# A change to a kernel

A Trainium2 kernel in raw Bass. Each change is traced through the code before it is run; then its result is given, and at the end why.

## The inputs

From the reference program:

~~~python
kernel_name = 'mk_gnn_ffn_d4_gnn_r8_32a928'
~~~

The reference program's inputs, by name, type and shape:

~~~text
x: float32 [256, 768]
src: int32 [4096]
dst: int32 [4096]
edge_type_3: int32 [4096]
L0_gnn_query_embs: float32 [8, 64, 768]
L0_gnn_W_rel1: float32 [3, 768, 768]
L0_gnn_W_root1: float32 [768, 768]
L0_gnn_b1: float32 [768]
L0_gnn_W_rel2: float32 [3, 768, 768]
L0_gnn_W_root2: float32 [768, 768]
L0_gnn_b2: float32 [768]
L0_gnn_Wg: float32 [768, 1536]
L0_gnn_bg: float32 [768]
L0_gnn_Wq: float32 [768, 1536]
L0_gnn_bq: float32 [768]
L0_ffn_g1: float32 [768]
L0_ffn_b1: float32 [768]
L0_ffn_g2: float32 [768]
L0_ffn_b2: float32 [768]
L0_ffn_Wr: float32 [768]
L0_ffn_br: float32 []
L0_ffn_Wq: float32 [768, 768]
L0_ffn_bq: float32 [768]
L0_ffn_Wk: float32 [768, 768]
L0_ffn_bk: float32 [768]
L0_ffn_Wv: float32 [768, 768]
L0_ffn_bv: float32 [768]
L0_ffn_Wo: float32 [768, 768]
L0_ffn_bo: float32 [768]
L0_ffn_Wm: float32 [768, 768]
L0_ffn_bm: float32 [768]
L0_ffn_W1: float32 [768, 384]
L0_ffn_bf1: float32 [384]
L0_ffn_W2: float32 [384, 768]
L0_ffn_bf2: float32 [768]
L1_gnn_W1: float32 [768, 1024]
L1_gnn_a_src1: float32 [4, 256]
L1_gnn_a_dst1: float32 [4, 256]
L1_gnn_b1: float32 [1024]
L1_gnn_g1: float32 [1024]
L1_gnn_be1: float32 [1024]
L1_gnn_Wr1: float32 [768, 1024]
L1_gnn_br1: float32 [1024]
L1_gnn_W2: float32 [1024, 768]
L1_gnn_a_src2: float32 [1, 768]
L1_gnn_a_dst2: float32 [1, 768]
L1_gnn_b2: float32 [768]
L1_gnn_g2: float32 [768]
L1_gnn_be2: float32 [768]
L1_gnn_Wr2: float32 [1024, 768]
L1_gnn_br2: float32 [768]
L1_ffn_Wr: float32 [8, 768]
L1_ffn_Wi: float32 [8, 384, 768]
L1_ffn_bi: float32 [8, 384]
L1_ffn_Wo: float32 [8, 768, 384]
L1_ffn_bo: float32 [8, 768]
L2_gnn_W1: float32 [1024, 768]
L2_gnn_att_src1: float32 [8, 128]
L2_gnn_att_dst1: float32 [8, 128]
L2_gnn_b1: float32 [1024]
L2_gnn_W2: float32 [768, 1024]
L2_gnn_att_src2: float32 [1, 768]
L2_gnn_att_dst2: float32 [1, 768]
L2_gnn_b2: float32 [768]
L2_ffn_gate_w: float32 [8, 768]
L2_ffn_gate_b: float32 [8]
L2_ffn_W1: float32 [8, 768, 768]
L2_ffn_B1: float32 [8, 768]
L2_ffn_W3: float32 [8, 768, 768]
L2_ffn_B3: float32 [8, 768]
L2_ffn_W2: float32 [8, 384, 768]
L2_ffn_B2: float32 [8, 768]
L2_ffn_Ws1: float32 [768, 768]
L2_ffn_Bs1: float32 [768]
L2_ffn_Ws3: float32 [768, 768]
L2_ffn_Bs3: float32 [768]
L2_ffn_Ws2: float32 [384, 768]
L2_ffn_Bs2: float32 [768]
L3_gnn_W: float32 [64, 64]
L3_gnn_attn_l: float32 [1, 12, 64]
L3_gnn_attn_r: float32 [1, 12, 64]
L3_gnn_W_res: float32 [64, 64]
L3_ffn_W_qkv: float32 [2304, 768]
L3_ffn_b_qkv: float32 [2304]
L3_ffn_W_gate: float32 [8, 768]
L3_ffn_b_gate: float32 [8]
L3_ffn_A: float32 [8, 16, 768]
L3_ffn_B_lora: float32 [8, 2304, 16]
L3_ffn_W_proj: float32 [768, 768]
L3_ffn_b_proj: float32 [768]
~~~

## The kernel

This version passes the check below. Parts that the changes do not touch are left out, as marked.

~~~python
from contextlib import ExitStack
import concourse.bass as bass
from concourse import mybir
P = 128
F32 = mybir.dt.float32
BF16 = mybir.dt.bfloat16
FR = mybir.dt.float32r
I32 = mybir.dt.int32
I16 = mybir.dt.int16
ALU = mybir.AluOpType
ACT = mybir.ActivationFunctionType
AX = mybir.AxisListType
N = 256
D = 768
# ... lines 15 to 87 left out
class Sem:
# ... lines 89 to 93 left out
    def also(self, *name):
        if name:
            assert self.point.get(name, self.count) == self.count, name
            self.point[name] = self.count
        return self.handle, self.step
# ... lines 99 to 104 left out
class Port:
# ... lines 106 to 109 left out
    def wait_ge(self, sem, *name):
        assert name or sem is self.own
        if isinstance(self.e, Tally):
            return
        value = sem.point[name] if name else sem.count
        if value > self.seen.get(id(sem), 0):
            self.e.wait_ge(sem.handle, value)
            self.seen[id(sem)] = value
def build(nc, dr, out, qgr):
    ctx = ExitStack()
    with ctx:
# ... lines 121 to 124 left out
        PS = ctx.enter_context(nc.psum_tensor("PS", [P, 4096], F32))
# ... lines 126 to 131 left out
        X = sb("X", 1536)
        XN = sb("XN", 1536)
# ... lines 134 to 142 left out
        with nc.sbuf_tensor("pad", [P, 8192], F32), nc.sbuf_tensor("AS", [P, 3072], FR) as AS, \
                nc.sbuf_tensor("XS", [P, 3072], FR) as XS, nc.sbuf_tensor("GS", [P, 3072], FR) as GS:
# ... lines 145 to 150 left out
        pe, act, vec, pool = newsem("pe_done"), newsem("act_done"), newsem("vec_done"), newsem("pool_done")
# ... lines 152 to 154 left out
        x_in, cols_in, edges_in, query_in, lora_in, stored = (newsem(n, 16) for n in (
# ... lines 156 to 159 left out
        sems = [pe, act, vec, pool, hi, lo, log, *landed, *rowin, x_in, cols_in, edges_in, query_in, lora_in, stored,
                pick_in, qg_out, *gin, *qin]
        T, A, V, G, L = Port(pe), Port(act), Port(vec), Port(pool), Port()
        x3 = X[:, :].rearrange("p (m f) -> p m f", m=2)
        xn3 = XN[:, :].rearrange("p (m f) -> p m f", m=2)
        XT = XTt[:, :].rearrange("p (k n) -> p k n", k=KT)
        AhT = AhTt[:, :].rearrange("p (r k n) -> p r k n", r=3, k=2)
        L3, L13 = (t[:, :].rearrange("p (m s) -> p m s", m=2) for t in (LOGS, LOGS1))
        ASv, XSv, GSv = (v[:, :].rearrange("p (a k n) -> p a k n", a=2, k=6) for v in (AS, XS, GS))
        HSv = HS[:, :].rearrange("p (a k n) -> p a k n", a=2, k=8)
        GH = [GS[:, 1536 * i:1536 * (i + 1)].rearrange("p (a k n) -> p a k n", a=2, k=3) for i in range(2)]
        def col(name, i=0, n=None):
            a, w = COLS[name]
            return cp[:, a + i:a + i + (w - i if n is None else n)]
# ... lines 174 to 177 left out
        def sm(name, n):
            if name not in smalls:
                at = sum(k for _, k in smalls.values())
                assert at + n <= 2560
                smalls[name] = (at, n)
            at, k = smalls[name]
            assert k == n, name
            return SM[:, at:at + n]
        def sm2(name, n):
            return sm(name, 2 * n).rearrange("p (m e) -> p m e", m=2)
# ... lines 188 to 199 left out
        turn = [0]
        def bank_at(i, name, *free):
            for sem, *point in held.get(i, ()):
                T.wait_ge(sem, *point)
            held[i] = free
            bank_of[name] = i
            return banks[i]
        def bank(name, *free):
            turn[0] += 1
            return bank_at((turn[0] - 1) % 8, name, *free)
        def ps(*name):
            return banks[bank_of[name]]
# ... lines 212 to 230 left out
        def feed_vec(upto):
            for i in range(V.fed, upto):
                if TILES[i].low == "V":
                    V.wait_ge(hi, "w", i)
                    V.e.tensor_tensor(w_lo(i), w_raw(i), w_hi(i), ALU.subtract).then_inc(*lo("w", i))
            V.fed = max(V.fed, upto)
        def feed_pool(upto):
            for i in range(G.fed, upto):
                if TILES[i].low == "G":
                    G.wait_ge(hi, "w", i)
                    G.e.tensor_tensor(w_lo(i), w_raw(i), w_hi(i), ALU.subtract).then_inc(*log("w", i))
            G.fed = max(G.fed, upto)
        def load_units(upto):
            for u in range(L.fed, len(UNITS)):
# ... lines 245 to 247 left out
                src = dr[name] if index is None else dr[name][index]
# ... lines 249 to 251 left out
                L.e.dma_start(raw[u % NRAW][:, 0:w], src[:, j * UNIT:j * UNIT + w]).then_inc(*landed[u % NRAW](u))
# ... lines 253 to 259 left out
        def load_row(name, width, free=None, parts=None):
            if free is not None:
                L.wait_ge(*free)
# ... lines 263 to 279 left out
        def tr(o, i):
            n = i.shape[0]
            return T.e.transpose(o, i, ident[0:n, 0:n])
# ... lines 283 to 288 left out
        def pe_gemm_T(name, t0, f0, f1, xs, free, before=None, more=None, at_=None):
# ... lines 290 to 302 left out
        def pe_gemm_N(name, t0, kt, nn, xs, free, before=None, more=None, wide=512, c0=0):
# ... lines 304 to 330 left out
        def pe_lin8(name, t0, us, free, before, at_, between=None):
            for u in us:
                bs = [bank_at(at_[u][m], (name, u, m), free(u, m)) for m in range(2)]
                for k in range(8):
# ... lines 335 to 341 left out
                    for m in range(2):
                        ms = slice(m * P, (m + 1) * P)
                        ins = mm(bs[m][:, 0:256], three_N(wh, wl, (HSv[:, 0, k, ms], HSv[:, 1, k, ms])), k == 0, k == 7)
                        if k == 7:
                            ins.then_inc(*pe(name, u, m))
                            if m and j == 2:
                                pe.also("w", i)
                        elif m and j == 2:
                            ins.then_inc(*pe("w", i))
        def pe_to_T(name, src, kt, before, free, at_=None):
            if at_ is None:
                bs = [bank((name, 2 * j), *free(2 * j)) for j in range(kt // 2)]
            else:
                bs = [bank_at(at_[j], (name, 2 * j), *free(2 * j)) for j in range(kt // 2)]
            for m in range(2):
                before(m)
                for k in range(kt):
                    h = (k % 2) * 256
                    ins = tr(bs[k // 2][:, h + m * P:h + (m + 1) * P], src[:, m, k * P:(k + 1) * P])
                    if m and k % 2:
                        ins.then_inc(*pe(name, k - 1))
        def warm(name, n):
            b = bank(("warm", name), (pe, "warm", name))
            T.wait_ge(cols_in, "cols")
# ... lines 366 to 368 left out
        def two(b):
            return b[:, :].rearrange("p (k n) -> p k n", k=2)
        def fetch(name, f):
            A.wait_ge(vec, "tiny")
            A.e.activation(sm("fetch" + name, 1), sm("tiny", 1), f).then_inc(*act())
# ... lines 374 to 377 left out
        def act_upper(h, src, *name):
            A.e.activation(h, src, ACT.Copy).then_inc(*act("upper", *name))
        def vec_lower(l, src, h, *name):
            V.wait_ge(act, "upper", *name)
            V.e.tensor_tensor(l, src, h, ALU.subtract).then_inc(*vec("lower", *name))
        def act_gemm(t0, n, evac=None, f0=0):
            for f in range(f0, n):
                feed_act(ahead(t0 + f))
                if evac is not None:
                    A.wait_ge(pe, "w", t0 + f)
                    evac(f)
        def vec_gemm(t0, n, evac=None, f0=0):
            for f in range(f0, n):
                feed_vec(ahead(t0 + f))
                if evac is not None:
                    V.wait_ge(pe, "w", t0 + f)
                    evac(f)
        def act_gemm_N(name, t0, kt, nn, evac=None):
            for j, c in enumerate(range(0, nn, 256)):
                feed_act(ahead(t0 + j * (2 if kt == 6 else 1)))
                if evac is not None and (c % 512 or c + 256 >= nn):
                    for m in range(2):
                        evac(name, m, c - c % 512, c + 256)
        def vec_gemm_N(name, t0, kt, nn, evac):
            for j, c in enumerate(range(0, nn, 256)):
                feed_vec(ahead(t0 + j * (2 if kt == 6 else 1)))
# ... lines 404 to 410 left out
        def vec_stats(name, src, F, before):
            half = F // 2
            for m in range(2):
                before(m)
                for c in range(2):
                    V.e.bn_stats(sm((name, "st", m), 12)[:, 6 * c:6 * c + 6],
                                 src[:, m, c * half:(c + 1) * half]).then_inc(*vec())
        def xstat(name, m, c0, c1):
            V.wait_ge(vec)
            for c in range(c0 // 256, c1 // 256):
                V.e.bn_stats(sm((name, "st", m), 18)[:, 6 * c:6 * c + 6], x3[:, m, 256 * c:256 * (c + 1)]).then_inc(*vec())
        def vec_moments(name, n):
            ag, rs = sm2((name, "ag"), 2), sm((name, "rs"), 2)
            V.wait_ge(vec)
            for m in range(2):
                V.e.bn_aggr(ag[:, m, :], sm((name, "st", m), n)).then_inc(*vec(name, "moments", m))
            V.wait_ge(act, name, "sqrt")
            V.e.reciprocal(rs, rs).then_inc(*vec())
            V.wait_ge(vec)
        def act_sqrt(name, then=None):
            fetch(name, ACT.Sqrt)
            A.wait_ge(vec, name, "moments", 1)
            A.wait_ge(cols_in, "cols")
            A.e.activation(sm((name, "rs"), 2), sm2((name, "ag"), 2)[:, :, 1], ACT.Sqrt,
                           bias=col("eps")).then_inc(*act(name, "sqrt"))
            if then is not None:
                fetch(name + "then", then)
        def vec_norm(name, src, dst, F):
            ag, rs = sm2((name, "ag"), 2), sm((name, "rs"), 2)
            for m in range(2):
                V.e.tensor_scalar(dst[:, m, 0:F], src[:, m, 0:F], ag[:, m, 0:1], rs[:, m:m + 1],
                                  ALU.subtract, ALU.mult).then_inc(*vec(name, m))
        def vec_ln(name, src, dst, F, stats=None):
            if stats is not None:
# ... lines 445 to 450 stand in the diff
        dcode = wk(16832, a=32)
        NB = 10
        oh = [wk(at, a=512).bitcast(BF16) for at in (*range(3072, 6144, 512), *range(14592, 16640, 512))]
        zero = AhTt[:, 0:128].bitcast(BF16)
        qT = wk(0, k=6, n=512)
        qh, ql = (v[:, :].rearrange("p (k n) -> p k n", k=6) for v in (AS, XS))
        qgf = wk(14336, m=4, f=768)
        qgs = QS[:, :].rearrange("p (a m f) -> p a m f", a=2, m=4)
        Cr = wk(6144, r=3, m=2, n=256)
        Cj = wk(6144, j=6, n=256)
        Cn = wk(7680, n=512)
        Cn3 = Cn.rearrange("p (m s) -> p m s", m=2)
        gq = FIRST["gq"]
        def adj_sync():
# ... lines 465 to 469 left out
            L.e.dma_start(x3, dr["x"].rearrange("(m p) f -> p m f", p=P)).then_inc(*x_in("x"))
            L.e.dma_start(XN[:, 0:1024], dr["pick"]).then_inc(*pick_in("pick"))
            L.e.dma_start(cp[:, :], dr["cols"]).then_inc(*cols_in("cols"))
# ... lines 473 to 480 left out
            qg_out.also("qg")
        def adj_pe():
            b = bank_at(7, ("wake",), (pe, "wake"))
# ... lines 484 to 487 left out
            acc = [bank_at(j, ("acc", j), (act, "Cr", j)) for j in range(6)]
# ... lines 489 to 496 left out
            def queries(c, i0):
                i = gq + c // 128
                bs = [bank_at(i0 + j, ("qg", c, j), (vec, "qgf", c, j)) for j in range(2)]
# ... lines 500 to 510 left out
                for j in (i, i + 1):
                    pe.also("w", j)
# ... lines 513 to 517 left out
            T.wait_ge(cols_in, "cols")
            for r in range(3):
                b = bank_at(2 + r, ("ah", r), (vec if r == 1 else act, "ah", r))
                for k in range(2):
                    for m in range(2):
                        ins = tr(b[:, k * 256 + m * P:k * 256 + (m + 1) * P], Cr[:, r, m, k * P:(k + 1) * P])
                ins.then_inc(*pe("ah", r))
            pe_to_T("xT0", xn3, KT, lambda m: T.wait_ge(vec, "ln0", m),
                    lambda k: [(act if k == 2 else vec, "xT0", k)], (5, 6, 7))
            queries(512, 0)
            turn[0] = 2
        def adj_act():
            feed_act(gq + 2)
            A.wait_ge(query_in, "queries")
            for k in range(6):
                act_upper(qh[:, k, :], qT[:, k, :], "q", k)
# ... lines 534 to 537 left out
            act_sqrt("ln0")
# ... lines 539 to 541 left out
            def queries(c):
                for j in range(2):
                    A.wait_ge(vec, "qgf", c, j)
                    act_upper(qgs[:, 0, 2 * j:2 * j + 2, c:c + 256], qgf[:, 2 * j:2 * j + 2, c:c + 256], "qg", c, j)
# ... lines 546 to 553 left out
        def adj_vec():
            V.e.memset(AhTt[:, 0:128], 0.0).then_inc(*vec("zero"))
            V.e.memset(sm("eps2", 1), 1e-10).then_inc(*vec())
            V.e.memset(sm("tiny", 1), 1.0).then_inc(*vec("tiny"))
# ... lines 558 to 560 left out
            V.e.scalar_tensor_tensor(out=dcode, in0=ef[:, 64:96], scalar=256.0, in1=ef[:, 32:64],
                                     op0=ALU.mult, op1=ALU.add).then_inc(*vec())
# ... lines 563 to 576 left out
            vec_ln("ln0", x3, xn3, D, lambda m: V.wait_ge(x_in, "x"))
# ... lines 578 to 588 left out
            V.e.reciprocal(cnt, cnt).then_inc(*vec())
            V.wait_ge(vec)
            V.e.tensor_tensor(Cj, Cj, cnt.unsqueeze(2).broadcast_to((P, 6, 256)), ALU.mult).then_inc(*vec("Cj"))
# ... lines 592 to 634 left out
        def rgcn_pe(n):
            def aggregate(r, f):
# ... lines 637 to 643 left out
                ins.then_inc(*pe("ag" + n, r, f))
# ... lines 645 to 665 left out
            products(t0 + 6, bs, False, False, as_at, lambda k: T.wait_ge(vec, "lower", "ag" + n, 0, k - k % 2))
            for f in range(0, 6, 2):
                aggregate(2, f)
            products(t0 + 12, bs, False, False, gs_at, lambda k: T.wait_ge(vec, "lower", "ag" + n, 1, k - k % 2))
            products(t0 + 18, bs, False, True, xs_at, lambda k: T.wait_ge(vec, "lower", "ag" + n, 2, k - k % 2))
# ... lines 671 to 675 left out
        def rgcn_act(n):
            t0 = FIRST["root" + n]
            def x_in_(k):
                src = XT if n == "1" else hT
# ... lines 680 to 685 left out
            def aggregate(r, f):
                A.wait_ge(pe, "ag" + n, r, f)
                if n == "1" and r == 1:
                    A.wait_ge(vec, "lower", "qg", 512, 1)
                act_upper(pair_of(AG_IN[r], 0, f), two(ps("ag" + n, r, f)), "ag" + n, r, f)
# ... lines 691 to 708 left out
            for f in range(6):
# ... lines 710 to 715 left out
                A.e.activation(hT[:, f, :], ps("hid" + n, f // 2)[:, (f % 2) * 256:(f % 2) * 256 + 256], ACT.Relu,
                               bias=col("g0b" + n, f, 1)).then_inc(*act("hid" + n, f))
# ... lines 718 to 720 left out
        def rgcn_vec(n):
            t0 = FIRST["root" + n]
            def x_in_(k):
                src = XT if n == "1" else hT
                vec_lower(pair_of(XSv, 1, k), src[:, k:k + 2, :], pair_of(XSv, 0, k), "x" + n, k)
            def aggregate(r, f):
                vec_lower(pair_of(AG_IN[r], 1, f), two(ps("ag" + n, r, f)), pair_of(AG_IN[r], 0, f), "ag" + n, r, f)
# ... lines 728 to 905 left out
        def gate_vec(n):
# ... lines 907 to 924 left out
            def weigh(p, q):
# ... lines 926 to 928 left out
                V.e.tensor_tensor(SG[p % NSG][:, q // 2, 0:1024], SP[q], GQ[p // 4 % 2][:, 0:1024],
                                  ALU.mult).then_inc(*vec("prod" + n, p, q))
# ... lines 931 to 957 left out
            for c in range(0, 6, 2):
                V.wait_ge(act, "tanh" + n, c)
                V.e.tensor_tensor(tq[:, c:c + 2, :], tq[:, c:c + 2, :], hT[:, c:c + 2, :],
                                  ALU.subtract).then_inc(*vec())
            for f in range(6):
# ... lines 963 to 972 left out
                V.e.tensor_tensor(tq[:, f, :], tq[:, f, :], aT[:, f, :], ALU.mult).then_inc(*vec())
# ... lines 974 to 980 left out
        def gate_pool(n):
            qq_ = FIRST["qq" + n]
            for p in range(NPR):
# ... lines 984 to 986 left out
                G.e.tensor_tensor(s, s, GQ[p // 4 % 2][:, 1024:1536].unsqueeze(1).broadcast_to((P, 2, 512)),
                                  ALU.mult).then_inc(*pool("prod" + n, p, 1))
# ... lines 989 to 1034 left out
        def logs_counts():
            G.wait_ge(vec, "Cn")
            G.wait_ge(pe, "ah", 2)
            G.wait_ge(cols_in, "cols")
            G.e.tensor_scalar(LOGS[:, :], Cn, 0.0, BIG, ALU.is_equal, ALU.mult).then_inc(*pool())
# ... lines 1040 to 1043 left out
            for m in range(2):
                G.e.tensor_tensor(LE3[:, m, :], L3[:, m, m * P:(m + 1) * P], off, ALU.mult).then_inc(*pool())
# ... lines 1046 to 1077 left out
        def pair_pe(a, qTv, kTv, vv, free):
# ... lines 1079 to 1087 left out
            def spread(i):
                b = bank_at(7, (n + "rb", i), (act, n + "rb", i))
                T.wait_ge(vec, n + "rs", i)
# ... lines 1091 to 1114 left out
        def pair_exp(a, i):
# ... lines 1116 to 1119 left out
            for h in range(2):
                bv = ps(n + "sc", i, h).rearrange("p (m n) -> p m n", m=2)
                for m in range(2):
                    A.e.activation(a.E[i % 2][:, h, m, :], bv[:, m, :], ACT.Exp, bias=a.least[i % 2][:, 2 * h + m:2 * h + m + 1],
                                   scale=-1.0, accum_out=a.rs[i % 2][:, m, h:h + 1]).then_inc(*act(n + "E", i, h, m))
# ... lines 1125 to 1151 left out
        def pair_vec(a, keep=None):
            n = a.name
            def ctx(i):
# ... lines 1155 to 1158 left out
                V.e.tensor_tensor(a.CT[i % 2], ps(n + "cx", i)[:, 0:256], a.RB[i % 2], ALU.mult).then_inc(*vec(n + "ctx", i))
            def lower(i):
                vec_lower(XSv[:, 1, i, :], a.CT[i % 2], XSv[:, 0, i, :], n + "ctx", i)
            for i in range(6):
                r = a.rs[i % 2]
                V.wait_ge(act, n + "E", i, 1, 1)
                V.e.reciprocal(r, r).then_inc(*vec())
                if keep is not None:
                    V.wait_ge(vec)
                    V.e.tensor_tensor(r, r, keep.broadcast_to((P, 2, 2)), ALU.mult).then_inc(*vec())
# ... lines 1169 to 1203 left out
        def l0ffn_pe():
# ... lines 1205 to 1209 left out
            mm(zb[:, 0:256], [(col("f0Wr", k, 1).broadcast_to((P, P)), nT[:, k, :]) for k in range(6)]).then_inc(*pe("z0"))
# ... lines 1211 to 1269 left out
            pe_to_T("nT1", xn3, KT, lambda m: T.wait_ge(vec, "f0c", m), lambda k: [(vec if k == 2 else act, "nT1", k)])
# ... lines 1271 to 1274 left out
        def affine_act(name, g, be, after=None):
# ... lines 1276 to 1289 left out
        def affine_vec(name, g, be, after=None):
# ... lines 1291 to 1299 left out
        def l0ffn_act():
# ... lines 1301 to 1305 left out
            A.e.activation(sm(("f0b", "rs"), 2), sm2(("f0a", "ag"), 2)[:, :, 1], ACT.Sqrt,
                           bias=sm("eps2", 1), scale=1.00001).then_inc(*act("f0b", "sqrt"))
            A.e.activation(sm(("f0a", "rs"), 2), sm2(("f0a", "ag"), 2)[:, :, 1], ACT.Sqrt,
                           bias=col("eps")).then_inc(*act("f0a", "sqrt"))
# ... lines 1310 to 1314 left out
            act_gemm(fq, 6, lambda f: A.e.activation(f0qA[:, f, :], ps("f0q", f)[:, 0:256], ACT.Identity,
                                                     bias=sm("f0bq8", 6)[:, f:f + 1], scale=-0.125).then_inc(*act("f0q", f)))
            act_gemm(fk, 6, lambda f: A.e.activation(f0kA[:, f, :], ps("f0k", f)[:, 0:256], ACT.Identity,
                                                     bias=col("f0bk", f, 1)).then_inc(*act("f0k", f)))
# ... lines 1319 to 1338 left out
        def l0ffn_vec():
            feed_vec(fq + NPAIR - 1)
            ag, once, twice = sm2(("f0a", "ag"), 2), sm(("f0a", "rs"), 2), sm(("f0b", "rs"), 2)
# ... lines 1342 to 1452 left out
            G.e.tensor_tensor(GSv[:, 1, :, :], mixT, GSv[:, 0, :, :], ALU.subtract).then_inc(*pool("lower", "mix"))
# ... lines 1454 to 1470 left out
        def gat_pe(g, row_of, xl_there, at=nothing):
            n, H, C = g.name, g.H, g.C
# ... lines 1473 to 1511 left out
        def gat_act(g, at=nothing):
            n, H = g.name, g.H
# ... lines 1514 to 1548 left out
        def weights_sums(g, m, h0, h1):
            dv = g.den[:, m, h0:h1]
            V.wait_ge(act, g.name + "exp", h1 - 1)
            V.e.tensor_scalar(dv, dv, 1e-16, None, ALU.add).then_inc(*vec())
            V.wait_ge(vec)
            V.e.reciprocal(dv, dv).then_inc(*vec())
        def gat_vec(g, evac, at=nothing):
            n, H, C = g.name, g.H, g.C
# ... lines 1557 to 1653 left out
        def one_leave(g, m, evac):
# ... lines 1655 to 1658 left out
            V.e.reciprocal(g.den[:, m, :], g.den[:, m, :]).then_inc(*vec())
# ... lines 1660 to 1664 left out
        def scale_add(dst, src, C, before):
            def f(m, h0, h1, c0, c1, p, den):
                before()
                for h in range(h0, h1):
                    a = h * C + c0
                    o = (h - h0) * C
                    V.e.scalar_tensor_tensor(out=dst[:, m, a:a + c1 - c0], in0=p[:, o:o + c1 - c0],
                                             scalar=den[:, h:h + 1], in1=src(m, slice(a, a + c1 - c0)),
                                             op0=ALU.mult, op1=ALU.add).then_inc(*vec())
            return f
        def xs_pe(name):
            pe_to_T(name + "T", xn3, KT, lambda m: T.wait_ge(vec, name, m), lambda k: [(vec, "lower", name, k)])
        def xs_act(name):
            for k in range(0, 6, 2):
                A.wait_ge(pe, name + "T", k)
                act_upper(pair_of(XSv, 0, k), two(ps(name + "T", k)), name, k)
        def xs_vec(name):
            for k in range(0, 6, 2):
                V.wait_ge(pe, name + "T", k)
                vec_lower(pair_of(XSv, 1, k), two(ps(name + "T", k)), pair_of(XSv, 0, k), name, k)
        def xt_pool(name):
            for k in range(0, 6, 2):
                G.wait_ge(vec, "lower", name, k)
                G.e.tensor_tensor(XT[:, k:k + 2, :], pair_of(XSv, 0, k), pair_of(XSv, 1, k), ALU.add).then_inc(*pool(name + "T", k))
# ... lines 1689 to 1713 left out
        def l1gnn_pe():
# ... lines 1715 to 1726 left out
            pe_to_T("h1T", g1o, 8, lambda m: T.wait_ge(vec, "g1ln", m), lambda k: [(act, "h1", k)], (0, 1, 2, 3))
# ... lines 1728 to 1778 left out
        def l1gnn_act():
# ... lines 1780 to 1783 left out
            def skip(f0, f1):
                act_gemm(wr1, f1, lambda f: A.e.activation(
                    rT[:, f, :], ps("g1r", f)[:, 0:256], ACT.Identity, bias=col("g1br1", f, 1)).then_inc(*act("g1r", f)), f0)
# ... lines 1787 to 1794 left out
            for k in range(0, 8, 2):
                A.wait_ge(pe, "h1T", k)
                for i in range(2):
                    A.e.activation(h1T[:, k + i, :], two(ps("h1T", k))[:, i, :], ACT.Relu, bias=col("g1be1", k + i, 1),
                                   scale=col("g1g1", k + i, 1)).then_inc(*act())
# ... lines 1800 to 1810 left out
        def l1gnn_vec():
# ... lines 1812 to 1820 left out
            def add_stat(m, h0, h1, c0, c1, p, den):
                add(m, h0, h1, c0, c1, p, den)
                V.wait_ge(vec)
                V.e.bn_stats(sm(("g1ln", "st", m), 12)[:, 3 * h0:3 * h0 + 6],
                             g1o[:, m, h0 * 256:h1 * 256]).then_inc(*vec())
# ... lines 1826 to 1829 left out
            for k in range(0, 8, 2):
                V.wait_ge(act, "h1", k)
# ... lines 1832 to 1859 left out
            ag, rr = sm2(("g1l2", "ag"), 2), sm(("g1l2", "rs"), 2)
            V.wait_ge(*row_sem("g1g2"))
            for m in range(2):
                V.e.scalar_tensor_tensor(out=g1o2[:, m, :], in0=g1o2[:, m, :], scalar=ag[:, m, 0:1],
                                         in1=row("g1g2")[:, 0:768], op0=ALU.subtract, op1=ALU.mult).then_inc(*vec("g1g2", m))
            V.wait_ge(vec)
            for m in range(2):
                V.e.scalar_tensor_tensor(out=x3[:, m, :], in0=g1o2[:, m, :], scalar=rr[:, m:m + 1], in1=x3[:, m, :],
                                         op0=ALU.mult, op1=ALU.add).then_inc(*vec("g1x", m))
# ... lines 1869 to 1874 left out
        def l1gnn_pool():
            for n in ("g1br2", "g1be2"):
                G.wait_ge(*row_sem(n))
                for m in range(2):
# ... lines 1879 to 1881 left out
                    G.e.tensor_tensor(x3[:, m, :], x3[:, m, :], row(n)[:, 0:768], ALU.add).then_inc(*pool(n, m))
# ... lines 1883 to 1892 left out
        def top2_rank(name, val, n, m):
# ... lines 1894 to 1901 left out
            V.e.tensor_tensor(q[:, m, :, :], q[:, m, :, :], lt8[:, 0:n, 0:n], ALU.mult).then_inc(*vec())
# ... lines 1903 to 1917 left out
        def vec_less8(name, z):
# ... lines 1919 to 1922 left out
            V.e.tensor_tensor(z, z, mx.unsqueeze(2).broadcast_to((P, 2, 8)), ALU.subtract).then_inc(*vec(name + "less"))
# ... lines 1924 to 1929 left out
        def vec_norm8(name, z):
# ... lines 1931 to 1934 left out
            V.e.reciprocal(s, s).then_inc(*vec())
            V.wait_ge(vec)
            V.e.tensor_tensor(z, z, s.unsqueeze(2).broadcast_to((P, 2, 8)), ALU.mult).then_inc(*vec())
# ... lines 1938 to 1992 left out
        def l1ffn_act():
            act_sqrt("f1a", ACT.Gelu)
            xs_act("f1a")
            for e in range(8):
                def gelu(k):
                    if e:
                        A.wait_ge(vec, "lower", "gelu", e - 1, k)
                    A.e.activation(gtmp[:, k, :], ps(("f1u", e), k)[:, 0:256], ACT.Gelu,
                                   bias=col("f1bi", e * 3 + k, 1)).then_inc(*act("gelu", e, k))
# ... lines 2002 to 2011 left out
        def l1ffn_vec():
            vec_ln("f1a", x3, xn3, D)
            xs_vec("f1a")
            def down(e):
                def out_(name, m, c0, c1):
# ... lines 2017 to 2020 left out
                    V.e.scalar_tensor_tensor(out=xv, in0=n_out(name, c0, c1, m), scalar=lg[:, m, e:e + 1], in1=xv,
                                             op0=ALU.mult, op1=ALU.add).then_inc(*vec("f1d", e, c0, m))
# ... lines 2023 to 2025 left out
            def route(part_):
# ... lines 2027 to 2034 left out
                else:
                    V.wait_ge(act, "f1exp")
                    V.e.tensor_tensor(lg, lg, sm2("f1sel", 8), ALU.mult).then_inc(*vec())
# ... lines 2038 to 2101 left out
        def l2gnn_act():
# ... lines 2103 to 2110 left out
            for k in range(0, 8, 2):
                A.wait_ge(pe, "h2T", k)
                A.e.activation(HSv[:, 0, k:k + 2, :], two(ps("h2T", k)), ACT.Relu).then_inc(*act("h2", k))
# ... lines 2114 to 2116 left out
        def l2gnn_vec():
# ... lines 2118 to 2120 left out
            def h2_lower(k):
                V.wait_ge(pe, "h2T", k)
                V.wait_ge(act, "h2", k)
                V.e.scalar_tensor_tensor(out=HSv[:, 1, k:k + 2, :], in0=two(ps("h2T", k)), scalar=0.0,
                                         in1=HSv[:, 0, k:k + 2, :], op0=ALU.max, op1=ALU.subtract).then_inc(*vec("lower", "h2", k))
# ... lines 2126 to 2133 left out
            for u in range(3):
# ... lines 2135 to 2137 left out
                if u == 1:
                    V.wait_ge(*row_sem("g2b2"))
                    V.e.tensor_tensor(x3, x3, bcast2("g2b2"), ALU.add).then_inc(*vec("g2x"))
            one_vec(gat2b)
            add = scale_add(x3, lambda m, c: x3[:, m, c], 768, lambda: V.wait_ge(vec, "g2x"))
# ... lines 2143 to 2177 left out
        def l2ffn_act():
            act_sqrt("f2a")
            xs_act("f2a")
            for e in range(9):
                i = e % 2
                def first(f):
# ... lines 2184 to 2186 left out
                    A.e.activation(hb[i][:, f, :], ps(("f2a", e), f)[:, 0:256], ACT.Identity,
                                   bias=b1).then_inc(*act("f2h", e, f))
# ... lines 2189 to 2207 left out
        def l2ffn_vec():
            vec_ln("f2a", x3, xn3, D)
            xs_vec("f2a")
            def down(e):
                def out_(name, m, c0, c1):
# ... lines 2213 to 2216 left out
                    if e < 8:
                        V.e.scalar_tensor_tensor(out=xv, in0=n_out(name, c0, c1, m), scalar=comb9[:, m, e:e + 1], in1=xv,
                                                 op0=ALU.mult, op1=ALU.add).then_inc(*vec("f2d", e, c0, m))
# ... lines 2220 to 2224 left out
            def route(f):
                if f == 0:
                    V.wait_ge(act, "f2exp")
                    vec_norm8("f2", sc8)
                    V.e.tensor_tensor(sg, sc8, col("f2gb").unsqueeze(1).broadcast_to((P, 2, 8)), ALU.add).then_inc(*vec())
# ... lines 2230 to 2235 left out
                elif f == 3:
                    keep = top2_pick("f2grp", 4)
                    V.e.tensor_scalar(keep, keep, 1.0, -BIG, ALU.subtract, ALU.mult).then_inc(*vec())
# ... lines 2239 to 2245 left out
                else:
# ... lines 2247 to 2249 left out
                    V.e.tensor_tensor(comb9[:, :, 0:8], sc8, sel, ALU.mult).then_inc(*vec("f2comb"))
            for e in range(9):
# ... lines 2252 to 2264 left out
                def second(f):
                    b3 = col("f2Bs3", f, 1) if e == 8 else col("f2B3", e * 6 + f, 1)
                    V.wait_ge(act, "f2h", e, f)
                    V.e.scalar_tensor_tensor(out=hb[i][:, f, :], in0=ps(("f2b", e), f)[:, 0:256], scalar=b3,
                                             in1=hb[i][:, f, :], op0=ALU.add, op1=ALU.mult).then_inc(*vec("f2h3", e, f))
# ... lines 2270 to 2276 left out
                def gated(ks, k):
# ... lines 2278 to 2280 left out
                    V.e.scalar_tensor_tensor(out=hl[:, ks, :], in0=hl[:, ks, :], scalar=1.0, in1=hg[:, ks, :],
                                             op0=ALU.add, op1=ALU.mult).then_inc(*vec())
                    V.wait_ge(vec)
                    V.wait_ge(act, "f2sig", e)
                    V.e.tensor_tensor(hl[:, ks, :], hl[:, ks, :], sgb[i][:, ks, :], ALU.mult).then_inc(*vec("f2g", e, k))
                vec_gemm(f2("b", e), 6, second)
                if e < 8:
# ... lines 2288 to 2290 left out
                    vec_lower(GH[i][:, 1, :, :], hl, GH[i][:, 0, :, :], "f2g", e, 2)
                    for k in range(2):
                        vec.also("lower", "f2g", e, k)
                else:
                    for k in range(3):
                        vec_lower(GH[0][:, 1, k, :], hl[:, k, :], GH[0][:, 0, k, :], "f2g", 8, k)
# ... lines 2297 to 2302 left out
        res = wk(1536, m=2, f=768)
        BD = col("g3BD")
        g3o = wk(3072, m=2, f=768)
        gat3 = Gat("g3_", 12, 64, ft, 4608, L3, (4, 5, 6, 7))
        VB = sm("g3VB", 24)
# ... lines 2308 to 2311 left out
        def l3gnn_pe():
            b = bank(("VB",), (act, "VB"))
            mm(b[:, 0:24], [(col("g3WD"), col("g3al"))]).then_inc(*pe("VB"))
            warm("g3a", WARM[4])
            pe_to_T("g3T", xn3, KT, lambda m: T.wait_ge(vec, "g3a", m), lambda k: [(act if k == 2 else vec, "g3T", k)],
# ... lines 2317 to 2320 left out
            b = bank_at(3, ("g3_ad",), (vec, "g3_dots"))
# ... lines 2322 to 2327 left out
            def features(i):
                if i == 0:
                    for m in range(2):
                        for k in range(6):
                            if k % 2 == 0:
                                b = bank_at(2 + 3 * m + k // 2, ("ft", m, k), (act, "ft", m, k), (vec, "res", m, k))
# ... lines 2334 to 2336 left out
            gat_pe(gat3, row_of, lambda: T.wait_ge(act, "ft", 1, 4), features)
            turn[0] = 0
        def ft_part(m, k):
            pv = ps("ft", m, k).rearrange("p (k a n) -> p k a n", k=2, a=2)
            c0 = k * P
            return ([v[:, m, c0:c0 + 256].rearrange("p (k n) -> p k n", k=2) for v in (ft, res)],
                    [pv[:, :, a, :] for a in range(2)])
        def l3gnn_act():
            A.wait_ge(pe, "VB")
            act_copy(VB, ps("VB")[:, 0:24], "VB")
            act_sqrt("g3a")
            A.wait_ge(pe, "g3T", 2)
            act_copy(XT[:, 2:4, :], two(ps("g3T", 2)), "g3T", 2)
            fetch("g3exp", ACT.Exp)
# ... lines 2351 to 2353 left out
                        for k in range(0, 6, 2):
                            A.wait_ge(pe, "ft", m, k)
                            A.wait_ge(vec, "f2d", 8, 512, 1)
                            to, of = ft_part(m, k)
                            act_copy(to[0], of[0], "ft", m, k)
            gat_act(gat3, features)
        def l3gnn_vec():
            vec_ln("g3a", x3, xn3, D)
            for k in (0, 4):
                V.wait_ge(pe, "g3T", k)
                vec_copy(XT[:, k:k + 2, :], two(ps("g3T", k)), "g3T", k)
# ... lines 2365 to 2371 stand in the diff
                            V.wait_ge(act, "ft", m, k)
                            to, of = ft_part(m, k)
                            vec_copy(to[1], of[1], "res", m, k)
            def out_(m, h0, h1, c0, c1, p, den):
                n = h1 - h0
# ... lines 2377 to 2390 stand in the diff
        f3qA, f3kA = wk(512, k=6, n=256), wk(2048, k=6, n=256)
        f3vA = wk(3584, m=2, f=768)
        att3 = Pairs("f3", [wk(5120, n=1024), wk(6144, n=1024)], [wk(7168, n=1024), wk(8192, n=1024)],
                     [wk(9216 + 256 * i, n=256) for i in range(2)], [wk(9728 + 256 * i, n=256) for i in range(2)])
        pr = sm2("f3pr", 8)
        def l3ffn_sync():
            load_units(zq + 15)
            load_row("f3bv", 768, (vec, "g2b_rows"))
            load_units(zq + 24)
            load_row("f3bp", 768, (vec, "g2x"))
            L.wait_ge(vec, "y", 0, 1)
            L.wait_ge(vec, "y", 512, 1)
            L.e.dma_start(out.rearrange("(m p) f -> p m f", p=P), x3).then_inc(*stored("out"))
# ... lines 2404 to 2410 stand in the diff
                T.wait_ge(lo, "w", zq + f)
                if f == 0:
                    T.wait_ge(vec, "lower", "f3a", 4)
                wh, wl = w_hi(zq + f), w_lo(zq + f)
                for k in range(6):
                    ks = slice(k * P, (k + 1) * P)
                    ins = mm(o, three_T(wh[:, ks], wl[:, ks], xs_at(k)), k == 0 and f % 2 == 0, False, True)
                ins.then_inc(*pe("w", zq + f))
            q_base(0)
            q_base(1)
            logits_pe("f3z", "f3gw", "f3a")
            T.wait_ge(lora_in, "lora")
            for m in range(2):
                b = bank(("ad", m), (vec, "ad", m))
# ... lines 2425 to 2428 left out
            b = bank(("adT",), (vec, "adT"))
            for m in range(2):
                T.wait_ge(vec, "ad", m)
                ins = tr(b[:, m * P:(m + 1) * P], ad[:, m, :])
# ... lines 2433 to 2438 left out
            pe_gemm_T("f3k", zk, 0, 6, xs_at, lambda f: (act, "f3k", f), None,
                      lambda f: [(LB[:, 768 + f * P:768 + (f + 1) * P], adT)], (4, 5, 6, 7))
            def there(i):
                T.wait_ge(act, "f3q", i)
                T.wait_ge(act, "f3k", i)
            for i in range(2):
                pair_scores(att3, i, f3qA, f3kA, there)
            turn[0] = 4
            pe_gemm_N("f3v", zv, 6, 768, xs_at, lambda c, m: (vec, "f3v", c, m), None,
                      lambda m, c0, c1: [(adT[:, m * P:(m + 1) * P], LB[:, 1536 + c0:1536 + c1])])
            T.wait_ge(vec, "f3v", 512, 1)
            pair_pe(att3, f3qA, f3kA, f3vA, there)
# ... lines 2451 to 2460 stand in the diff
            A.wait_ge(pe, "f3q")
            A.wait_ge(vec, "f3bq8")
            for f in range(6):
                A.e.activation(f3qA[:, f, :], ps("f3q", f // 2)[:, (f % 2) * 256:(f % 2) * 256 + 256], ACT.Identity,
                               bias=sm("f3bq8", 6)[:, f:f + 1], scale=-0.125).then_inc(*act("f3q", f))
            act_gemm(zk, 6, lambda f: A.e.activation(f3kA[:, f, :], ps("f3k", f)[:, 0:256], ACT.Identity,
                                                     bias=col("f3bk", f, 1)).then_inc(*act("f3k", f)))
            fetch("f3exp", ACT.Exp)
            for i in range(2):
                feed_act(ahead(zv + 2 * i))
                pair_exp(att3, i)
            feed_act(ahead(zv + 4))
# ... lines 2473 to 2481 stand in the diff
                              ALU.add).then_inc(*vec("f3zraw"))
            vec_softmax8("f3", pr)
            vec_norm8("f3", pr)
            sel = vec_top2("f3", pr, 8)
            V.e.tensor_tensor(pr, pr, sel, ALU.mult).then_inc(*vec())
            V.wait_ge(vec)
            V.e.tensor_scalar(pr, pr, 2.0, None, ALU.mult).then_inc(*vec())
            V.wait_ge(vec)
            for m in range(2):
                V.wait_ge(pe, "ad", m)
                V.e.tensor_tensor(ad[:, m, :].rearrange("p (n r) -> p n r", n=8),
                                  ps("ad", m)[:, 0:P].rearrange("p (n r) -> p n r", n=8),
                                  pr[:, m, :].unsqueeze(2).broadcast_to((P, 8, 16)), ALU.mult).then_inc(*vec("ad", m))
            vec_gemm(zq, 6, None, 2)
            V.wait_ge(pe, "adT")
            vec_copy(adT, ps("adT")[:, 0:256], "adT")
            V.e.tensor_scalar(sm("f3bq8", 6), col("f3bq"), -0.125, None, ALU.mult).then_inc(*vec("f3bq8"))
            vec_gemm(zk, 6)
            V.wait_ge(*row_sem("f3bp"))
            V.e.tensor_tensor(x3, x3, bcast2("f3bp"), ALU.add).then_inc(*vec("f3x"))
# ... lines 2502 to 2507 left out
            feed_vec(ahead(zv))
            pair_least(att3, 0)
            pair_least(att3, 1)
            feed_vec(ahead(zv + 2))
            v_out(0, 512)
            feed_vec(ahead(zv + 4))
            v_out(512, 768)
            pair_vec(att3)
            def y_out(name, m, c0, c1):
                V.wait_ge(pe, name, c1 - 256, m)
                V.wait_ge(vec, "f3x")
                V.e.tensor_tensor(x3[:, m, c0:c1], x3[:, m, c0:c1], n_out(name, c0, c1, m), ALU.add).then_inc(*vec("y", c0, m))
            vec_gemm_N("f3y", zp, 6, 768, y_out)
        def l3ffn_pool():
            xt_pool("f3a")
# ... lines 2523 to 2533 left out
        def tensor_program(e):
            T.start(e)
            held.clear()
            turn[0] = 0
# ... lines 2538 to 2596 left out
def _lay(i):
# ... lines 2598 to 2609 left out
    def two(a, b, n):
        a, b = (v.reshape(P, -1, n * TILE) for v in (a, b))
        return np.stack([a, b], 2).reshape(P, -1)
# ... lines 2613 to 2702 left out
def kernel(**inputs):
# ... lines 2704 to 2707 left out
    dr = {k: nc.dram_tensor(k + "_in", v.shape, mybir.dt.from_np(v.dtype), kind="ExternalInput").ap()
# ... lines 2709 to 2714 left out
~~~

## The check

Each version is built for the chip and then run in the instruction-level simulator with its race detector on. The run must end, and the outputs must be finite and agree with the reference within bounds. A version can fail by a data race, a semaphore race, a deadlock, NaN or inf, wrong values, a read of memory that it has not written, or a refusal by the build. The simulator fills memory that was never written with NaN and refuses most reads of bytes that still belong to an earlier tile.

## Change 1, to the kernel above

~~~diff
--- before.py
+++ after.py
@@ -445,6 +445,41 @@
                 vec_stats(name, src, F, stats)
             vec_moments(name, 12 if stats is not None else 18)
             vec_norm(name, src, dst, F)
+        def half_ln(name, m, n=18):
+            V.wait_ge(vec)
+            V.e.bn_aggr(sm2((name, "ag"), 2)[:, m, :], sm((name, "st", m), n)).then_inc(*vec(name, "moments", m))
+        def half_sqrt(name, m):
+            A.wait_ge(vec, name, "moments", m)
+            A.wait_ge(cols_in, "cols")
+            A.e.activation(sm((name, "rs"), 2)[:, m:m + 1], sm2((name, "ag"), 2)[:, m, 1:2], ACT.Sqrt,
+                           bias=col("eps")).then_inc(*act(name, "sqrt", m))
+        def half_norm(name, m, src):
+            ag, rs = sm2((name, "ag"), 2), sm((name, "rs"), 2)
+            V.wait_ge(act, name, "sqrt", m)
+            V.e.reciprocal(rs[:, m:m + 1], rs[:, m:m + 1]).then_inc(*vec())
+            V.wait_ge(vec)
+            for i, (c0, c1) in enumerate(((0, 256), (256, D))):
+                V.e.tensor_scalar(xn3[:, m, c0:c1], src[:, m, c0:c1], ag[:, m, 0:1], rs[:, m:m + 1],
+                                  ALU.subtract, ALU.mult).then_inc(*vec(name, m, i))
+        def half_turn(name, m, at_):
+            for k in range(0, 6, 2):
+                b = bank_at(at_[k // 2], (name + "T", m, k), (vec, "lower", name, m, k))
+                if k < 4:
+                    T.wait_ge(vec, name, m, k // 2)
+                for j in range(2):
+                    ins = tr(b[:, j * P:(j + 1) * P], xn3[:, m, (k + j) * P:(k + j + 1) * P])
+                ins.then_inc(*pe(name + "T", m, k))
+        def half_of_x(name, m, k):
+            return ps(name + "T", m, k)[:, 0:256].rearrange("p (k n) -> p k n", k=2)
+        def half_upper(name, m, k):
+            A.wait_ge(pe, name + "T", m, k)
+            act_upper(XSv[:, 0, k:k + 2, m * P:(m + 1) * P], half_of_x(name, m, k), name, m, k)
+        def half_lower(name, m, k):
+            V.wait_ge(pe, name + "T", m, k)
+            vec_lower(XSv[:, 1, k:k + 2, m * P:(m + 1) * P], half_of_x(name, m, k),
+                      XSv[:, 0, k:k + 2, m * P:(m + 1) * P], name, m, k)
+            if m:
+                vec.also("lower", name, k)
         ei = wk(16640, a=96).bitcast(I32)
         io16 = wk(16896, a=384).bitcast(I16)
         ef = wk(16736, a=96)
@@ -2365,7 +2400,17 @@
             V.wait_ge(pe, "g3_ad")
             V.e.tensor_scalar(gat3.ad, ps("g3_ad")[:, 0:24].rearrange("p (m h) -> p m h", m=2), 0.8, None,
                               ALU.mult).then_inc(*vec("g3_dots"))
+            def close(m, c0, c1):
+                V.wait_ge(vec)
+                V.e.tensor_tensor(g3o[:, m, c0:c1], g3o[:, m, c0:c1], res[:, m, c0:c1], ALU.add).then_inc(*vec())
+                V.wait_ge(vec)
+                V.e.scalar_tensor_tensor(out=x3[:, m, c0:c1], in0=g3o[:, m, c0:c1], scalar=0.0, in1=x3[:, m, c0:c1],
+                                         op0=ALU.max, op1=ALU.add).then_inc(*vec())
+                xstat("f3a", m, c0, c1)
             def residual(i):
+                if i == gat3.H + 1:
+                    for m in range(2):
+                        close(m, 0, 512)
                 if i == 1:
                     for m in range(2):
                         for k in range(0, 6, 2):
@@ -2377,14 +2422,10 @@
                 V.e.tensor_tensor(g3o[:, m, h0 * 64:h1 * 64].rearrange("p (h c) -> p h c", h=n),
                                   p.rearrange("p (h c) -> p h c", h=n),
                                   den[:, h0:h1].unsqueeze(2).broadcast_to((P, n, 64)), ALU.mult).then_inc(*vec())
+                if h1 == gat3.H:
+                    close(m, 512, 768)
+                    half_ln("f3a", m)
             gat_vec(gat3, out_, residual)
-            V.wait_ge(vec)
-            V.e.tensor_tensor(g3o, g3o, res, ALU.add).then_inc(*vec())
-            V.wait_ge(vec)
-            for m in range(2):
-                V.e.scalar_tensor_tensor(out=x3[:, m, :], in0=g3o[:, m, :], scalar=0.0, in1=x3[:, m, :],
-                                         op0=ALU.max, op1=ALU.add).then_inc(*vec("g3x", m))
-                xstat("f3a", m, 0, 768)
         zq, zk, zv, zp = (FIRST["f3" + n] for n in "qkvp")
         ad = wk(0, m=2, f=128)
         adT = wk(256, n=256)
@@ -2404,7 +2445,9 @@
             L.wait_ge(stored, "out")
         def l3ffn_pe():
             warm("f3a", WARM[4])
-            xs_pe("f3a")
+            half_turn("f3a", 0, (0, 1, 2))
+            half_turn("f3a", 1, (3, 6, 7))
+            turn[0] = 4
             bs = [bank(("f3q", j), (act, "f3q", 2 * j + 1)) for j in range(3)]
             def q_base(f):
                 o = bs[f // 2][:, (f % 2) * 256:(f % 2) * 256 + 256]
@@ -2451,10 +2494,13 @@
             turn[0] = 0
             pe_gemm_N("f3y", zp, 6, 768, xs_at, lambda c, m: (vec, "y", c, m), lambda k: T.wait_ge(vec, "lower", "f3ctx", k))
         def l3ffn_act():
-            A.wait_ge(vec, "g3x", 1)
             feed_act(zq + NPAIR - 1)
-            act_sqrt("f3a")
-            xs_act("f3a")
+            fetch("f3a", ACT.Sqrt)
+            for m in range(2):
+                half_sqrt("f3a", m)
+            for m in range(2):
+                for k in range(0, 6, 2):
+                    half_upper("f3a", m, k)
             act_gemm(zq, 2)
             act_softmax8("f3", pr)
             act_gemm(zq, 6, None, 2)
@@ -2473,9 +2519,13 @@
             pair_act(att3, none)
             act_gemm_N("f3y", zp, 6, 768)
         def l3ffn_vec():
+            feed_vec(zq + 1)
+            for m in range(2):
+                half_norm("f3a", m, x3)
+            for m in range(2):
+                for k in range(0, 6, 2):
+                    half_lower("f3a", m, k)
             feed_vec(zq + NPAIR - 1)
-            vec_ln("f3a", x3, xn3, D)
-            xs_vec("f3a")
             vec_gemm(zq, 2)
             V.wait_ge(pe, "f3z")
             V.e.tensor_tensor(pr, logits("f3z"), col("f3gb").unsqueeze(1).broadcast_to((P, 2, 8)),
~~~

### Trace

1. The hunks.
- Hunk 1 adds `half_ln`, `half_sqrt`, `half_norm`, `half_turn`, `half_of_x`, `half_upper`, `half_lower`: a per-m layer norm and transpose, touching SM slots "ag", "rs", "st", `xn3`, `XSv`, PSUM, and sems vec, act, pe.
- Hunk 2 adds `close(m, c0, c1)` (g3o += res, x3 += relu(g3o), `xstat`), called for columns 0:512 at `i == gat3.H + 1` = 13.
- Hunk 3 calls `close(m, 512, 768)` and `half_ln` in `out_` when `h1 == 12`, and removes the whole-tensor tail with point "g3x".
- Hunk 4 replaces `xs_pe("f3a")` with `half_turn` on banks (0,1,2) and (3,6,7), then `turn[0] = 4`.
- Hunk 5 drops `A.wait_ge(vec, "g3x", 1)`, and uses `half_sqrt` and `half_upper`.
- Hunk 6 splits `feed_vec` and uses `half_norm` and `half_lower`.

2. Shapes and SM sizes. `xstat` asks `sm((name,"st",m), 18)` and `half_ln` defaults to n=18, so the size assert holds. (0,512) runs c = 0,1 into stats columns 0:12; (512,768) runs c = 2 into 12:18. "ag" is 4 wide and "rs" 2 wide as before. `fetch("f3a", ...)` uses the name that `act_sqrt("f3a")` used. `half_of_x` is [P,2,128], equal to `XSv[:, 0, k:k+2, m*P:(m+1)*P]`, with n = 3072/12 = 256. `vec_lower` has one PSUM input. Operands are legal.

3. `close` ordering. Each read follows `V.wait_ge(vec)`: add, stt, `bn_stats` (inside `xstat`), `bn_aggr` (inside `half_ln`). Does `close(m,0,512)` run after heads 0 to 7 of g3o are written, and is the hook called with 13 at all? 512/64 = 8 heads, so (0,8),(8,12) fits the split. The body of `gat_vec` is left out, so this cannot be traced.

4. Norm chain. `half_sqrt` waits (vec,"f3a","moments",m) and writes `rs[:, m]`. `half_norm` waits (act,"f3a","sqrt",m), takes the reciprocal, waits `V.wait_ge(vec)`, and writes `xn3` 0:256 then 256:768 with points ("f3a",m,0),("f3a",m,1). `half_turn`: k=0 waits point 0 and reads columns 0:256; k=2 waits point 1 and reads 256:512; k=4 reads 512:768, already covered by point 1. All reads of `xn3` are covered.

5. Point names. `vec.also("lower","f3a",k)` for m=1 recreates the points used by `xt_pool` and by `T.wait_ge(vec,"lower","f3a",4)`. They follow all m=0 lowers in vec count, so both halves are covered. `half_lower` waits pe and, through `vec_lower`, (act,"upper","f3a",m,k), so ACT's read of a bank ends before the vector read of it begins.

6. Banks in `l3ffn_pe`. `half_turn` puts m=0 on 0,1,2 and m=1 on 3,6,7. Bank 6 is held with (vec,"lower","f3a",1,2), bank 7 with (...,1,4). `turn[0] = 4`, and `bank` uses `(turn-1) % 8` after the increment, so f3q gets 4,5,6. `bank_at(6)` waits for lower(1,2), which needs only transposes already issued. Turn is now 7. `logits_pe` is left out. "ad" twice and "adT" follow it. Before, the sequence was warm 0, xs 1 to 3, f3q 4 to 6, so everything from f3q on keeps its banks. `f3k` at (4,5,6,7) is unchanged. Every reuse goes through `held`.

7. Warm bank. `warm` takes bank 0 (turn was 0), held with (pe,"warm","f3a"). `half_turn` m=0, k=0 then waits on PE's own point. The increment is in left-out lines, but it belongs to an instruction issued before this wait. No cycle arises from it.

8. Do the first transposes wait on gat3's bank release? Banks 1,2,3,6,7 are taken through `bank_at`, which waits on whatever gat3 recorded, on vec or act points that precede l3ffn in both queues. Those points need only PE work issued earlier.

9. Deadlock through the feeds. Vector order: `feed_vec(zq+1)`, norms, lowers, `feed_vec(zq+NPAIR-1)`. The feed waits (hi,"w",zq), produced by `feed_act(zq+NPAIR-1)`, first in `l3ffn_act`. ACT then does sqrt (needs moments from `l3gnn_vec`), then uppers (need transposes, which need norms, which need sqrt). Could `feed_act` need a vector lower of a later tile that now comes after the norms? Slot reuse for tile i concerns a tile < zq, or raw units of earlier tiles. If a raw unit for tiles up to zq+NPAIR−2 had to wait on lo of tile zq+1 or later, ACT and vector would cycle. The ring sizes and `feed_act` are left out. On the printed lines PE waits (lo,"w",zq+f) only in `q_base`, after all transposes, and the second feed supplies it.

10. Removed wait `A.wait_ge(vec,"g3x",1)`. It stood before `feed_act(zq+NPAIR-1)`, so it ordered ACT's writes of `w_hi` for tiles zq onward after the end of `l3gnn_vec`. Sqrt did not need it, since it waits for moments. So its purpose concerns the feed, or ACT's later writes. Later writes: `half_upper` into `XSv` now follows moments m=1 (both sqrts come first), which is after all `close` work, so these are covered. `f3qA` (wk 512:2048, overlapping `res` at 1536:3072) and `f3kA` come later still. Only `feed_act` is left uncovered. Does `w_hi` alias something vector uses in l3gnn? Vector's l3gnn buffers printed include wk regions 1536 (`res`), 3072 (`g3o`), 4608 onward (gat3), XT, x3. The definitions of `w_hi` and `wk` are left out. The l0 analogue `feed_vec(fq + NPAIR - 1)` suggests a ring of pair slots. Layer l3gnn shows no weight tiles in its printed lines (it uses `col("g3WD")`, `BD`), so the slots were last used in l2ffn, and `feed_act` presumably keeps its own slot wait; the printed lines neither show that wait nor show an alias. The old wait can equally have been a scheduling delay.

11. Other uses of "g3x". A remaining wait on it would give a missing point at build. The printed lines show only the removed one; `load_row` waits on "g2x" and "g2b_rows".

12. New overlap: PE, ACT and vector timing against `xn3` and `XSv`. `half_norm` overwrites `xn3`, read by the "g3T" transposes; vector already waited (pe,"g3T",4), the last increment there, and matmuls complete in order, as the Trainium skill page "PSUM — Partial Sum Buffer" states. `XSv` last readers are l2ffn PE work; ACT waited on later pe points such as "ft". Writes of `ad` at wk 0:256 and the f3 buffers keep their old order after the vector tail. `close` at i=13 reads `res`, written at i=1 on vector and ordered by the own-semaphore wait.

13. Values. Per column the arithmetic is the same as the removed tail: add, relu-add, stats in three 256 chunks, aggregate, sqrt, reciprocal, normalise, transpose, hi/lo split. Layout k,n in `XSv` matches the old `pair_of` fill with m in columns m·128.

14. Weighing. No printed line yields a certain fault. The possible ones, in order met: `close(m,0,512)` at hook 13 depending on unseen `gat_vec` order, then `feed_act` without "g3x" racing vector, then a feed cycle. The riskiest new printed access is f3q's write into bank 6, just used by the m=1 transposes; `bank_at` closes it by waiting (vec,"lower","f3a",1,2). The forecast is a pass, with a data race from the dropped wait as the main remaining risk.

Verdict before the run: it passes the check (chance of passing: 62 in 100).

### Result

The version passed the check. It also gave the right result on a Trainium2 chip.

## Why change 1 passed

A near version failed with a data race:

~~~text
PsumBankConflict: PSUM bank conflict (core 0): PE WRITE(PS) and the earlier Activation READ(PS) both use PSUM bank 1, partitions 0-31, and nothing orders them: the earlier instruction is Activation instruction #1055 and engine PE is only synchronized with Activation instructions through #1054.
Prior Instruction I-2507 : ACT Activation wait:S[pe_done]>=998 out=[dt.float32r@XS_set:[[3072, 128], [256, 2], [1, 128]]] in=[dt.float32@PS_set+512:[[4096, 128], [256, 2], [1, 128]], 0, 1, 0] func=ActivationFunctionType.Copy  update:S[act_done]++1
[cut]
~~~

From that version to this one:

~~~diff
--- before.py
+++ after.py
@@ -462,23 +462,20 @@
                 V.e.tensor_scalar(xn3[:, m, c0:c1], src[:, m, c0:c1], ag[:, m, 0:1], rs[:, m:m + 1],
                                   ALU.subtract, ALU.mult).then_inc(*vec(name, m, i))
-        def half_turn(name, m, at_=None):
-            for k in range(6):
-                if m == 0 and k % 2 == 0:
-                    free = (vec, "lower", name, k)
-                    bank((name + "T", k), free) if at_ is None else bank_at(at_[k // 2], (name + "T", k), free)
-                if k in (0, 2):
+        def half_turn(name, m, at_):
+            for k in range(0, 6, 2):
+                b = bank_at(at_[k // 2], (name + "T", m, k), (vec, "lower", name, m, k))
+                if k < 4:
                     T.wait_ge(vec, name, m, k // 2)
-                h = (k % 2) * 256
-                ins = tr(ps(name + "T", k - k % 2)[:, h + m * P:h + (m + 1) * P], xn3[:, m, k * P:(k + 1) * P])
-                if k % 2:
-                    ins.then_inc(*pe(name + "T", m, k - 1))
-        def half_of_bank(name, m, k):
-            return two(ps(name + "T", k))[:, :, m * P:(m + 1) * P]
+                for j in range(2):
+                    ins = tr(b[:, j * P:(j + 1) * P], xn3[:, m, (k + j) * P:(k + j + 1) * P])
+                ins.then_inc(*pe(name + "T", m, k))
+        def half_of_x(name, m, k):
+            return ps(name + "T", m, k)[:, 0:256].rearrange("p (k n) -> p k n", k=2)
         def half_upper(name, m, k):
             A.wait_ge(pe, name + "T", m, k)
-            act_upper(XSv[:, 0, k:k + 2, m * P:(m + 1) * P], half_of_bank(name, m, k), name, m, k)
+            act_upper(XSv[:, 0, k:k + 2, m * P:(m + 1) * P], half_of_x(name, m, k), name, m, k)
         def half_lower(name, m, k):
             V.wait_ge(pe, name + "T", m, k)
-            vec_lower(XSv[:, 1, k:k + 2, m * P:(m + 1) * P], half_of_bank(name, m, k),
+            vec_lower(XSv[:, 1, k:k + 2, m * P:(m + 1) * P], half_of_x(name, m, k),
                       XSv[:, 0, k:k + 2, m * P:(m + 1) * P], name, m, k)
             if m:
@@ -2449,6 +2446,7 @@
         def l3ffn_pe():
             warm("f3a", WARM[4])
-            for m in range(2):
-                half_turn("f3a", m)
+            half_turn("f3a", 0, (0, 1, 2))
+            half_turn("f3a", 1, (3, 6, 7))
+            turn[0] = 4
             bs = [bank(("f3q", j), (act, "f3q", 2 * j + 1)) for j in range(3)]
             def q_base(f):
~~~

The place most open to failure is the PSUM layout of the per-half transposes. Once the norm runs per m, ScalarE and VectorE read the m=0 result while PE transposes m=1. The Trainium skill page "PSUM — Partial Sum Buffer" gives the rule: two engines on one bank and quadrant collide even at disjoint columns, so the guard is by bank.

This version gives each half its own banks: `half_turn("f3a", 0, (0, 1, 2))` and `half_turn("f3a", 1, (3, 6, 7))`. Each `bank_at` records `(vec, "lower", name, m, k)`, which the next user of that bank waits on. `vec_lower` waits on act "upper" first, so that one point covers both readers.

The near version took banks only `if m == 0 and k % 2 == 0`, and wrote m=1 into the same banks at `h + m * P`, waiting only on `(vec, name, m, k // 2)`. After `warm` on bank 0, k=0 got bank 1. The message names bank 1, a PE write, and I-2507, a Copy from PS into XS shaped [256,2],[1,128]: its source offset 512 (column 0 of bank 1) and destination offset 0 make it `half_upper` for m=0, k=0. The PE instruction is cut from the message, but the next write to bank 1 is the first m=1 transpose. Its wait reaches ScalarE only through the m=1 sqrt, the instruction just before that Copy, which matches #1054 against #1055. In `xs_pe` the shared bank was safe because `if m and k % 2` signals only after both halves. By that page such a collision corrupts reads on the chip (no chip run of the near version is shown).

The trace in hindsight. The forecast was right. Two details are off, neither touching the verdict. Step 9 says the second feed supplies `(lo, "w", zq + f)`, but for f = 0 the first feed, `feed_vec(zq + 1)`, already covers tile zq, and for f = 3 to 5 the feeds inside `vec_gemm` do. Step 10 calls `feed_act` the only ScalarE work left uncovered, but `fetch("f3a", ACT.Sqrt)` also lost the "g3x" wait; it writes only its own SM slot. Step 6 decided it: it listed banks 0,1,2 against 3,6,7 and closed the reuse of bank 6 through `held`. It never asked whether PE writing m=1 collides with the readers of m=0, the risk the near version shows, and step 14 named bank 6 as riskiest instead.

Steps 3, 7, 8, 9 and 10 rested on left-out lines; step 10's "presumably keeps its own slot wait" was a guess. The pass settles these for this run: the hook at 13 gave right values, the feeds did not cycle, and the detector reported no race from dropping "g3x".

To carry over. When a PE stage is split into parts so that readers start on the first part early, check that each later part's PE write goes to another PSUM bank, or waits for the earlier part's readers. Disjoint columns of one bank and quadrant do not separate two engines.
